# A change to a kernel

A Trainium2 kernel in raw Bass. Each change is traced through the code before it is run; then its result is given, and at the end why.

## The inputs

From the reference program:

~~~python
kernel_name = 'mk_flamingo_gated_d4_seqx_r8_4c2d30'
~~~

The reference program's inputs, by name, type and shape:

~~~text
x: float32 [16, 56, 256]
ctx_512: float32 [16, 1500, 64]
g_xattn: float32 [4]
g_ffn: float32 [4]
L0_xattn_Wq: float32 [256, 256]
L0_xattn_Wkv_expand: float32 [512, 64]
L0_xattn_Wout: float32 [256, 256]
L0_ffn_router_weight: float32 [64, 256]
L0_ffn_router_bias: float32 [64]
L0_ffn_expert_bias: float32 [64, 256]
L1_xattn_Wq: float32 [2048, 256]
L1_xattn_w_kc_q: float32 [16, 128, 192]
L1_xattn_w_kc_kv: float32 [16, 128, 64]
L1_xattn_W_qr: float32 [16, 192, 64]
L1_xattn_W_kr: float32 [16, 64, 64]
L1_xattn_Wo: float32 [256, 2048]
L1_ffn_w_gate: float32 [1024, 256]
L1_ffn_w_up: float32 [1024, 256]
L1_ffn_w_down: float32 [256, 1024]
L2_xattn_Wq: float32 [2048, 256]
L2_xattn_w_kc_q: float32 [16, 128, 192]
L2_xattn_w_kc_kv: float32 [16, 128, 64]
L2_xattn_W_qr: float32 [16, 192, 64]
L2_xattn_W_kr: float32 [16, 64, 64]
L2_xattn_Wo: float32 [256, 2048]
L2_ffn_SU_ug: float32 [256]
L2_ffn_SU_dp: float32 [1024]
L2_ffn_Wscale_ug: float32 [2048]
L2_ffn_Wscale_dp: float32 [256]
L2_ffn_W_up: float32 [1024, 256]
L2_ffn_W_gate: float32 [1024, 256]
L2_ffn_W_down: float32 [256, 1024]
L3_xattn_Wq: float32 [256, 256]
L3_xattn_Wkv_expand: float32 [512, 64]
L3_xattn_Wout: float32 [256, 256]
L3_ffn_router_w: float32 [8, 256]
L3_ffn_w_gate_up: float32 [8, 256, 1024]
L3_ffn_w_down: float32 [8, 512, 256]
L3_ffn_shared_gate_up: float32 [256, 1024]
L3_ffn_shared_down: float32 [512, 256]
~~~

## The kernel

This version passes the check below. Parts that the changes do not touch are left out, as marked.

~~~python
from contextlib import ExitStack
import numpy as np
import concourse.bass as bass
from concourse import mybir
F32 = mybir.dt.float32
F32R = mybir.dt.float32r
BF16 = mybir.dt.bfloat16
ACT = mybir.ActivationFunctionType
ALU = mybir.AluOpType
X = mybir.AxisListType.X
B, S, C = 16, 56, 256
T = B * S
TP = 2 * S
NT = T // TP
HALF = T // 2
CC = C // 128
LK, DC = 1500, 64
NH = 16
HP = NH // 2
HD = C // NH
SK = 64
# ... lines 22 to 30 left out
ROUND = 12582912.0
# ... lines 32 to 79 left out
        at = 0
# ... lines 81 to 111 left out
class Weights:
    def __init__(self, nc, g, stage):
# ... lines 114 to 116 left out
        self.cleared = self.a.sem("cleared")
        self.padded = self.a.sem("padded")
        self.came = self.a.sem("came")
    def put(self, shape, *loads):
        buffer = self.a.sb("", shape)
        self.loads += [(buffer if part is None else part(buffer), src) for part, src in loads]
        return buffer
    def clear(self, pool):
        for part in self.zeros:
            pool.memset(part, 0.0).then_inc(self.cleared, 1)
    def pad(self, engine):
        for part in self.pads:
            engine.memset(part, 0.0).then_inc(self.padded, 1)
    def cleared_all(self, engine):
        if self.zeros:
            engine.wait_ge(self.cleared, len(self.zeros))
# ... lines 133 to 135 left out
    def load(self, sp):
        if self.zeros:
            sp.wait_ge(self.cleared, len(self.zeros))
# ... lines 139 to 153 left out
    for _ in range(count):
        pe.matmul(to, g.ident[:, :], g.ident[:, :], start=True, stop=True)
class Norm:
# ... lines 157 to 208 left out
    def low_tiles(self, dve):
        high, low = self.split
        for t in range(NT):
            at = slice(t * TP, (t + 1) * TP)
            dve.wait_ge(self.xnT_ready, t + 1)
            dve.tensor_tensor(low[:, :, at], self.turned[:, t % 2, 0:2 * TP].rearrange("p (c n) -> p c n", c=CC),
                              high[:, :, at].bitcast(F32), ALU.subtract).then_inc(self.low_ready, 1)
# ... lines 216 to 248 left out
        g, at = self.g, slice(t, t + 1)
# ... lines 250 to 303 left out
def causal_attention(nc, g, d, layer, weights, ahead, later=None, loads=None):
    gate = g.gates[0:TP, layer:layer + 1]
    NP = B // 2
    with ExitStack() as ctx:
# ... lines 308 to 312 left out
        if layer:
            keys, sc = a.sb("keys", [128, 8, 8, SK]), a.sb("scores", [128, 3, NH, SK])
        else:
            place = g.q[:, :, :].rearrange("p j t -> p (j t)")
            keys = place[:, 0:64 * SK].rearrange("p (n h k) -> p n h k", n=8, h=8)
# ... lines 318 to 350 left out
        with nc.Block() as block:
# ... lines 352 to 360 left out
            def _(pool):
# ... lines 362 to 369 left out
                for n in range(2 * B):
# ... lines 371 to 373 left out
                    pool.tensor_tensor(keys[:, n % 8, :, :],
# ... lines 375 to 378 left out
            def _(pe):
# ... lines 380 to 410 left out
                def scores(p):
                    pe.wait_ge(keys_ready, 4 * p + 4)
                    if p >= 2:
                        pe.wait_ge(shifted, p - 1)
                    for c in range(CC):
                        pe.matmul(ps_s[p % 2][:, c, :], identb[:, :], maskb[:, :, :], start=True, stop=False)
                    for e in range(2):
                        b = 2 * p + e
                        for c in range(CC):
                            last = pe.matmul(ps_s[p % 2][64 * e:64 * e + 64, c, :], qT[:, c, b * S:b * S + 64],
                                             keys[:, (4 * p + 2 * e + c) % 8, :, :], start=False, stop=True)
                    last.then_inc(scores_done, 1)
# ... lines 423 to 431 left out
                def output(p):
# ... lines 433 to 435 left out
                    for e in range(2):
                        for j in range(HP):
                            c, r = j // 4, 32 * (j % 4)
                            last = pe.matmul(ps_o[r:r + 32, c * 128 + e * 64:c * 128 + e * 64 + 64],
                                             values[:, 2 * p + e, j, :, :], wT[:, p % 2, j, e * 64:e * 64 + 64],
                                             start=True, stop=True, tile_position=(0, r))
# ... lines 442 to 451 left out
                for p in range(NP + 3):
                    if p < NP:
                        scores(p)
# ... lines 455 to 533 left out
            def _(dve):
# ... lines 535 to 537 left out
                def soft(p):
# ... lines 539 to 544 left out
                    scores = ps_s[p % 2][:, :, :].rearrange("p c (h k) -> p (c h) k", k=SK)
                    step(dve.tensor_reduce(mx[:, u, :], scores, X, ALU.max))
                    dve.tensor_tensor(sc[:, p % 3, :, :], scores, mx[:, u, :].unsqueeze(2).to_broadcast([128, NH, SK]),
# ... lines 548 to 582 left out
def top8_ffn(nc, g, weights, later):
    E = 64
    gate = g.gates[0:TP, 4:5]
    with ExitStack() as ctx:
# ... lines 587 to 600 left out
        part = PlainFold(a, later, range(HP // 2), ps_z, ps_y, ps_t)
# ... lines 602 to 613 left out
        with nc.Block() as block:
# ... lines 615 to 619 left out
            def _(pe):
# ... lines 621 to 625 left out
                for n in range(part.steps):
                    part.tensor_step(pe, n)
                pe.wait_ge(part.a_ready, HP // 2)
# ... lines 629 to 642 left out
            def _(act):
                for n in range(part.steps):
                    part.scalar_step(act, n)
# ... lines 646 to 651 left out
                for half in range(2):
                    act.wait_ge(turned, 4 * half + 4)
                    act.copy(wT[0:E, half, :], ps_t[0:E, half, 0:4 * TP]).then_inc(wT_ready, 1)
# ... lines 655 to 680 left out
def latent_outputs(a, norm):
    return dict(ps=norm.turned, folded=a.sem("folded"), taken=a.sem("folded_taken"))
def out_weights_tensor(pe, f, wkv, wo):
    for j in range(HP):
        if j >= 2:
            pe.wait_ge(f["taken"], j - 1)
        for e in range(2):
            last = pe.matmul(f["ps"][64 * e:64 * e + 64, j % 2, 0:C], wkv[:, 2 * j + e, :], wo[:, 2 * j + e, :],
                             start=True, stop=True)
        last.then_inc(f["folded"], 1)
def out_weights_scalar(act, f, fold):
    for j in range(HP):
        act.wait_ge(f["folded"], j + 1)
        act.copy(fold[:, j, :], f["ps"][:, j % 2, 0:C]).then_inc(f["taken"], 1)
class LatentFirst:
    THIRD = LK // 3
    MAX_ROWS = 32
    def __init__(self, nc, g, d, layer):
        self.d = d
        self.ctx = ExitStack()
        self.a = a = Alloc(nc, self.ctx, f"latent{layer}", g.arena)
        self.raw_came = [a.sem(f"raw_came{u}") for u in range(2)]
        self.rawT_came = [a.sem(f"rawT_came{u}") for u in range(2)]
        self.kA_came = [a.sem(f"kA_came{u}") for u in range(3)]
        self.tables, self.tablesT, self.filled, self.marked, self.roped, self.val_ready, self.product, self.keys_roped, self.high_ready, self.low_ready = (
            a.sem(n) for n in ("tables", "tablesT", "filled", "marked", "roped", "val_ready", "product", "keys_roped", "high_ready", "low_ready"))
    def place(self):
        a = self.a
        self.ropeT = a.sb("ropeT", [128, 2, LK])
        self.rawT = [a.sb("rawT0", [128, 2, LK])]
        self.kA = [a.sb(f"kA{u}", [128, LK], F32R) for u in range(2)]
        self.kB = [a.sb(f"kB{u}", [128, LK], F32R) for u in range(2)]
        self.high = a.sb("high", [128, LK], F32R)
        self.rope = a.sb("rope", [KP, 2, KT, DC])
        self.raw = [a.sb("raw0", [KP, KT, DC])]
        self.turned_half = a.sb("turned_half", [KP, KT, DC])
        self.val = [a.sb("val0", [KP, KT, DC + 1])]
    def part(self, m):
        return slice(m * self.THIRD, (m + 1) * self.THIRD)
    def low(self, p):
        return self.rawT[p % 2][:, 1, :].bitcast(F32R)
    def load_rows(self, sp, b):
        wait_from(sp, self.val_ready, b - 1)
        sp.dma_start(self.raw[b % 2][:, :, :].rearrange("p t e -> p (t e)"),
                     self.d["ctx"].rearrange("b (p n) -> b p n", p=KP)[b]).then_inc(self.raw_came[b % 2], 16)
    def load_columns(self, sp, b):
        p = b // 2
        if p >= 2:
            sp.wait_ge(self.kA_came[(2 * p - 3) % 3], 48 * ((2 * p - 3) // 3 + 1))
        for to, v, at, n in ((0, 0, 0, DC), (0, 1, DC // 2, DC // 2), (DC // 2, 1, 0, DC // 2)):
            sp.dma_start(self.rawT[p % 2][b % 2 * DC + to:b % 2 * DC + to + n, v, :],
                         self.d["ctx_cols"].rearrange("b (p n) -> b p n", p=DC)[b, at:at + n, :]).then_inc(self.rawT_came[p % 2], 16)
    def store_keys(self, sp, b):
# ... lines 734 to 740 stand in the diff
        for b in range(2):
            self.load_columns(sp, b)
            sp.dma_start(self.ropeT[b * DC:b * DC + DC, :, :], self.d["rope_kT"].rearrange("(v p) n -> p v n", v=2)).then_inc(self.tablesT, 16)
        self.load_rows(sp, 0)
        sp.dma_start(self.rope[:, :, :, :], self.d["rope_k"].rearrange("v p (t e) -> p v t e", t=KT)).then_inc(self.tables, 16)
    def store(self, sp):
        for b in range(2):
            self.store_keys(sp, b)
    def fill(self, pool):
# ... lines 750 to 759 stand in the diff
        if m == 0:
            pool.wait_ge(self.tablesT, 32)
            pool.wait_ge(self.rawT_came[p % 2], p // 2 * 96 + 96)
        pool.tensor_tensor(x[:, :, at], x[:, :, at], self.ropeT[:, :, at], ALU.mult).then_inc(self.product, 1)
    def rope_sum(self, pool, p, m):
        at, x = self.part(m), self.rawT[p % 2]
        pool.wait_ge(self.product, 3 * p + m + 1)
        pool.tensor_tensor(x[:, 0, at], x[:, 0, at], x[:, 1, at], ALU.add).then_inc(self.keys_roped, 1)
    def rope_keys(self, pool, p):
        for m in range(3):
            self.rope_product(pool, p, m)
        for m in range(3):
            self.rope_sum(pool, p, m)
    def low_keys(self, pool, p):
        pool.wait_ge(self.high_ready, p + 1)
        pool.tensor_tensor(self.low(p), self.rawT[p % 2][:, 0, :], self.high[:, :].bitcast(F32), ALU.subtract).then_inc(self.low_ready, 1)
    def turn_rows(self, pool, b):
        if b == 0:
            pool.wait_ge(self.tables, 16)
        pool.wait_ge(self.raw_came[b % 2], b // 2 * 16 + 16)
        wait_from(pool, self.val_ready, b)
        for lo, hi in ((0, 32), (32, 0)):
            last = pool.tensor_tensor(self.turned_half[:, :, lo:lo + 32], self.raw[b % 2][:, :, hi:hi + 32], self.rope[:, 1, :, lo:lo + 32], ALU.mult)
        last.then_inc(self.roped, 1)
    def scale_rows(self, pool, b):
        pool.wait_ge(self.roped, 2 * b + 1)
        pool.tensor_tensor(self.raw[b % 2][:, :, :], self.raw[b % 2][:, :, :], self.rope[:, 0, :, :], ALU.mult).then_inc(self.roped, 1)
    def add_rows(self, pool, b):
        pool.wait_ge(self.roped, 2 * b + 2)
        pool.tensor_tensor(self.val[b % 2][:, :, 0:DC], self.raw[b % 2][:, :, :], self.turned_half[:, :, :], ALU.add).then_inc(self.val_ready, 1)
    def rope_rows(self, pool, b):
        self.turn_rows(pool, b)
        self.scale_rows(pool, b)
        self.add_rows(pool, b)
    def high_keys(self, act, p):
        act.wait_ge(self.keys_roped, 3 * p + 3)
        if p:
            act.wait_ge(self.kA_came[(2 * p - 1) % 3], 48 * ((2 * p - 1) // 3 + 1))
            act.wait_ge(self.low_ready, p)
        act.copy(self.high[:, :], self.rawT[p % 2][:, 0, :]).then_inc(self.high_ready, 1)
def plain_weights(nc, g, d):
    w = Weights(nc, g, "q1_w")
    both = lambda name, n: [d[name].rearrange("r (j e i) -> r j e i", j=HP, e=2)[:, :, e, :] for e in range(2)]
    w.wqrT = w.put([128, HP, DQ], *((lambda v, e=e: v[64 * e:64 * e + 64, :, :], both("L1_wqrT", DQ)[e]) for e in range(2)))
    w.wkrT = w.put([128, HP, 2, DC], *((lambda v, e=e: v[64 * e:64 * e + 64, :, e, :], both("L1_wkrT", DC)[e]) for e in range(2)))
    w.zeros = [w.wkrT]
    w.wcqT = w.put([DQ // 2, 2, NH, HK], (None, d["L1_wcqT"].rearrange("i (u h k) -> i u h k", u=2, h=NH)))
    w.wq = w.put([128, NH, C], (None, d["L1_wq"].rearrange("k (h n) -> k h n", h=NH)))
    w.wkv = w.put([128, NH, DC], (None, d["L1_wkv"].rearrange("k (h n) -> k h n", h=NH)))
    w.wo = w.put([128, NH, C], (None, d["L1_wo"].rearrange("k (h n) -> k h n", h=NH)))
    w.a_out = w.a.sb("a", [128, HP, CC, 2, DC])
    return w
class PlainFold:
# ... lines 813 to 950 left out
def queries_roped(nc, g, d, q, fold, w, first):
# ... lines 952 to 955 left out
    with ExitStack() as ctx:
# ... lines 957 to 960 left out
        G = a.sb("G", [128, CC, 2, NH * LO], F32R)
# ... lines 962 to 980 left out
        with nc.Block() as block:
# ... lines 982 to 992 left out
            def _(pe):
                for n in range(3 * QUADS):
# ... lines 995 to 997 left out
                    for v in range(2):
                        to = ps_q[:, 0, n % 2, v * 128:(v + 1) * 128]
                        if t == 1:
                            for r in range(2):
                                last = pe.matmul(to[64 * r:64 * r + 64, :], flat(v, slice(n * 128 + 64 * r, n * 128 + 64 * r + 64)),
                                                 wkrT[:, 2 * k + r, :, :], start=True, stop=True, tile_position=(0, 64 * r))
# ... lines 1004 to 1020 left out
                def wide(n):
# ... lines 1022 to 1024 left out
                    for v in range(2):
                        for c in range(CC):
                            at, x = (3 * k + t) * 128, slice(h * HALF, (h + 1) * HALF)
                            to, high, low = ps_g[:, n % 2, v, 0:HALF], G[:, c, v, at:at + 128], Gl[k][:, c, v, t * 128:(t + 1) * 128]
                            pe.matmul(to, high, xh[:, c, x], start=(c == 0), stop=False)
                            pe.matmul(to, high, xl[:, c, x], start=False, stop=False)
                            last = pe.matmul(to, low, xh[:, c, x], start=False, stop=(c == CC - 1))
                        last.then_inc(u_done, 1)
                def narrow(n):
# ... lines 1034 to 1036 left out
                    for v in range(2):
                        pe.wait_ge(u_ready, 2 * n + v + 1)
                        for e, bank, first, final in (((0, 0, v == 0, v == 1), (1, 0, v == 0, False)), ((1, 0, False, v == 1), (0, 1, v == 0, False)),
                                                      ((0, 1, False, v == 1), (1, 1, v == 0, v == 1)))[t]:
                            last = pe.matmul(ps_q[64 * e:64 * e + 64, group % 2, bank, 0:HALF], z[:, 3 * k + t, v, e, :], ur[:, n % BUF, 2 * v, :],
                                             start=first, stop=final, tile_position=(0, 64 * e))
# ... lines 1043 to 1056 left out
                for h in range(NH):
                    act.wait_ge(g_done, h + 1)
                    act.copy(G[:, :, :, h * LO:(h + 1) * LO],
                             ps_g[:, h // 2 % 2, h % 2, 0:CC * DQ].rearrange("p (c v n) -> p c v n", c=CC, v=2)).then_inc(g_ready, 1)
                out_weights_scalar(act, f, fold)
                norm.scalar_tiles(act)
                for group in range(2 * QUADS):
                    k, h = group // 2, group % 2
                    if group == 5:
                        first.high_keys(act, 0)
                    for bank in range(2):
                        act.wait_ge(q_done, 3 * group + 2 + bank)
                        act.copy(q[:, 2 * k + bank, h * HALF:(h + 1) * HALF], ps_q[:, group % 2, bank, 0:HALF]).then_inc(q_taken, 1)
            @block.vector
            def _(dve):
                norm.all_moments(dve)
                for h in range(NH):
                    if h == 6:
                        norm.scale_all(dve)
                    dve.wait_ge(g_ready, h + 1)
                    dve.tensor_tensor(Gl[h // 4][:, :, :, h % 4 * LO:(h % 4 + 1) * LO],
                                      ps_g[:, h // 2 % 2, h % 2, 0:CC * DQ].rearrange("p (c v n) -> p c v n", c=CC, v=2),
                                      G[:, :, :, h * LO:(h + 1) * LO].bitcast(F32), ALU.subtract).then_inc(g_low, 1)
                norm.low_tiles(dve)
                dve.wait_ge(came_o, 48)
                for n in range(NU):
                    dve.wait_ge(u_done, 2 * n + 2)
                    if n >= BUF:
                        dve.wait_ge(q_done, n - BUF + 1)
                    for i, (source, table) in enumerate(((0, 0), (1, 1), (1, 2), (0, 3))):
                        dve.tensor_tensor(ur[:, n % BUF, i, :].rearrange("p (b s) -> p b s", s=S),
                                          ps_g[:, n % 2, source, 0:HALF].rearrange("p (b s) -> p b s", s=S),
                                          rope[:, table, n % 3, :].unsqueeze(1).to_broadcast([128, B // 2, S]),
                                          ALU.mult).then_inc(u_scaled, 1)
            @block.gpsimd
            def _(pool):
                for n in range(NU):
                    for v in range(2):
                        pool.wait_ge(u_scaled, 4 * n + 2 * v + 2)
                        pool.tensor_tensor(ur[:, n % BUF, 2 * v, :], ur[:, n % BUF, 2 * v, :], ur[:, n % BUF, 2 * v + 1, :], ALU.add).then_inc(u_ready, 1)
                    if n == 1:
                        pool.wait_ge(f["folded"], HP)
                        first.fill(pool)
                    if 4 <= n < 7:
                        first.rope_product(pool, 0, n - 4)
                    if 7 <= n < 10:
                        first.rope_sum(pool, 0, n - 7)
                    if n == 10:
                        first.turn_rows(pool, 0)
                    if n == 11:
                        first.scale_rows(pool, 0)
                    if n == 12:
                        first.add_rows(pool, 0)
                    if n == 17:
# ... lines 1111 to 1117 stand in the diff
    NX = 3 * QTL
    THIRD, MAX_ROWS = n.THIRD, n.MAX_ROWS
    NPAIR = B // 2
    LAST = QTL - 1
    def queries_of(c, r):
        return (c % 2 * GH + (c // 2 * 128 + r)) if c < LAST else r // 64 * GH + LAST * 64
    with ExitStack() as ctx:
        a = Alloc(nc, ctx, f"latent{layer}", g.arena)
        ctx.callback(n.ctx.close)
        n.rawT.append(a.sb("rawT1", [128, 2, LK]))
        n.kA.append(a.sb("kA2", [128, LK], F32R))
        n.kB.append(a.sb("kB2", [128, LK], F32R))
        n.raw.append(a.sb("raw1", [KP, KT, DC]))
        n.val.append(a.sb("val1", [KP, KT, DC + 1]))
        kA, kB, val = n.kA, n.kB, n.val
        qh = [a.sb(f"qh{u}", [128, GH], F32R) for u in range(2)]
        qA = [a.sb(f"qA{u}", [128, G8], F32R) for u in range(3)]
        ql = [a.sb(f"ql{u}", [128, GH], F32R) for u in range(2)]
        qB = [a.sb(f"qB{u}", [128, G8], F32R) for u in range(2)]
        w = [nc.alloc_sbuf_tensor_at(f"latent{layer}_w{u}", [KP, G8], F32, offset=g.xnT_at + 4 * G8 * u) for u in range(2)]
        w += [a.sb(f"w{u}", [KP, G8]) for u in range(2, ROUND)]
        mask = nc.alloc_sbuf_tensor_at(f"latent{layer}_mask", [MAX_ROWS, QTL, 128], F32, offset=g.xn_at)
        mx = a.sb("mx", [128, 2, MAX_ROWS])
        rec = a.sb("rec", [128, QTL])
        osb = a.sb("osb", [128, QTL, DC])
        if magnitudes is not None:
            PIECES = 2 * B
            PIECE = FF * C // (16 * PIECES)
            lanes = [nc.alloc_sbuf_tensor_at(f"latent{layer}_lanes{u}", [48, 1 + PIECE], F32, offset=g.xn_at + 4 * (QTL * 128 + u * (PIECE + 8)))
                     for u in range(2)]
            lanes_came = [a.sem(f"lanes_came{u}") for u in range(2)]
            lanes_summed = a.sem("lanes_summed")
        psW = a.ps("psW", [128, 3, 512])
        psS = a.ps("psS", [128, 2, 2, 512])
        psO = a.ps("psO", [128, 512])
        sums = psO[:, 0:QTL * (DC + 1)].rearrange("p (c n) -> p c n", n=DC + 1)
        spare = psS[:, :, :, :].rearrange("p u h n -> p (u h) n")
        qA_came = [a.sem(f"qA_came{u}") for u in range(3)]
        qB_came = [a.sem(f"qB_came{u}") for u in range(2)]
        names = ("mask_came", "cleared", "qh_ready", "ql_ready", "max_scores", "max_ready", "maxima_ready", "max_turned", "row_ready",
# ... lines 1158 to 1163 stand in the diff
            @block.sync
            def _(sp):
                def store_queries(b):
                    u = b % 3
                    sp.wait_ge(qh_ready, b + 1)
                    for e in range(2):
                        for r in range(2):
                            sp.dma_start(qA[u][r * 64:r * 64 + 64, e * GH:(e + 1) * GH].bitcast(F32),
                                         qh[b % 2][e * 64:e * 64 + 64, :].bitcast(F32)).then_inc(qA_came[u], 16)
                def store_low_queries(b):
# ... lines 1174 to 1180 stand in the diff
                    sp.dma_start(lanes[m % 2][:, 1:1 + PIECE], d["L1_lanes"][:, m * PIECE:(m + 1) * PIECE]).then_inc(lanes_came[m % 2], 16)
                store_queries(0)
                store_queries(1)
                sp.dma_start(mask[:, :, :], d["max_mask"].rearrange("p (c n) -> p c n", n=128)).then_inc(mask_came, 16)
                store_low_queries(0)
                n.load_columns(sp, 2)
                n.load_columns(sp, 3)
                n.load_rows(sp, 1)
                for b in range(B - 1):
                    if magnitudes is not None:
                        load_magnitudes(2 * b)
                        load_magnitudes(2 * b + 1)
                    store_low_queries(b + 1)
                    if b + 2 < B:
                        wait_from(sp, scores_done, b * KT)
                        n.store_keys(sp, b + 2)
                        n.load_rows(sp, b + 2)
                        store_queries(b + 2)
                    if b % 2 == 0 and b // 2 + 2 < NPAIR:
                        n.load_columns(sp, b + 4)
                        n.load_columns(sp, b + 5)
                if magnitudes is not None:
                    load_magnitudes(PIECES - 2)
                    load_magnitudes(PIECES - 1)
            @block.gpsimd
            def _(pool):
                def low_queries(b):
                    pool.wait_ge(qh_ready, b + 1)
                    if b >= 2:
                        pool.wait_ge(qB_came[b % 2], 32 * (b // 2))
                    pool.tensor_tensor(ql[b % 2][:, :].rearrange("p (j s) -> p j s", s=S), q[:, :, b * S:(b + 1) * S],
                                       qh[b % 2][:, :].bitcast(F32).rearrange("p (j s) -> p j s", s=S), ALU.subtract).then_inc(ql_ready, 1)
                pool.memset(mx[:, :, :], 0.0).then_inc(cleared, 1)
# ... lines 1214 to 1223 stand in the diff
                n.rope_keys(pool, 1)
                for b in range(B - 1):
                    n.turn_rows(pool, b + 1)
                    n.scale_rows(pool, b + 1)
                    wait_from(pool, av_done, b * KT // 2)
                    n.add_rows(pool, b + 1)
                    if b == 0:
                        n.low_keys(pool, 1)
                    if b + 2 < B:
                        low_queries(b + 2)
                    if b % 2 == 1 and (b + 3) // 2 < NPAIR:
                        n.rope_keys(pool, (b + 3) // 2)
                        n.low_keys(pool, (b + 3) // 2)
            @block.tensor
            def _(pe):
                def score_for_max(b, x, alone=False):
                    u, j, m = b % 3, x // 3, x % 3
                    if x == 0:
# ... lines 1242 to 1249 stand in the diff
                def scores(b, t):
                    u = b % 3
                    if t == 0:
                        pe.wait_ge(row_ready, b + 1)
                        pe.wait_ge(n.kA_came[u], keys_here(b))
                        pe.wait_ge(qB_came[b % 2], 32 * (b // 2) + 32)
                    if t >= 2:
                        pe.wait_ge(exp_done, b * KT + t - 1)
                    to, at = psS[0:KP, t % 2, :, :], slice(t * KP, (t + 1) * KP)
                    for h in range(2):
                        pe.matmul(to[:, h, 0:GH], kA[u][:, at], qA[u][:, h * GH:(h + 1) * GH], start=True, stop=False)
                        last = pe.matmul(to[:, h, 0:GH], kB[u][:, at], qB[b % 2][:, h * GH:(h + 1) * GH], start=False, stop=True)
                    last.then_inc(scores_done, 1)
                def attend(b, t):
                    pe.wait_ge(exp_done, b * KT + t + 1)
                    if t == 0:
                        pe.wait_ge(n.val_ready, b + 1)
                        wait_from(pe, o_ready, b)
                    for c in range(QTL):
                        for r in range(0, 128, 64):
                            last = pe.matmul(sums[r:r + 64, c, :], w[t % ROUND][:, queries_of(c, r):queries_of(c, r) + 64], val[b % 2][:, t, :],
                                             start=(t == 0 and c == 0), stop=(t == KT - 1), tile_position=(0, r), skip_group_check=True)
                    if t % 2:
                        last.then_inc(av_done, 1)
                def turn_output(b):
                    pe.wait_ge(o_ready, b + 1)
                    for c in range(0, LAST, 2):
                        pe.transpose(psW[:, 0, c * 64:c * 64 + 128], osb[:, c:c + 2, :].rearrange("p c n -> p (c n)"), g.ident[:, :])
                    for e in range(2):
                        last = pe.matmul(psW[e * 64:e * 64 + 64, 0, LAST * 64:GH], osb[:, LAST, :], g.ident[:, e * 64:e * 64 + 64],
                                         start=True, stop=True, tile_position=(0, e * 64))
                    last.then_inc(out_turned, 1)
                keep_busy(pe, g, psO[:, 0:128], 18)
                pe.wait_ge(cleared, 6)
                for x in range(NX):
                    score_for_max(0, x, alone=True)
                turn_maxima(0)
                for b in range(B):
# ... lines 1288 to 1307 stand in the diff
            def _(act):
                def high_queries(b):
                    if b >= 2:
                        act.wait_ge(qA_came[(b - 2) % 3], 64 * set_turn(b - 2))
                        act.wait_ge(ql_ready, b - 1)
                    act.copy(qh[b % 2][:, :].rearrange("p (j s) -> p j s", s=S), q[:, :, b * S:(b + 1) * S]).then_inc(qh_ready, 1)
                def take_output(b):
                    act.wait_ge(out_turned, b + 1)
                    act.copy(q[:, :, b * S:(b + 1) * S], psW[:, 0, 0:GH].rearrange("p (j s) -> p j s", s=S)).then_inc(out_taken, 1)
                def exp(b, t):
                    act.wait_ge(scores_done, b * KT + t + 1)
                    wait_from(act, av_done, (b * KT + t - ROUND) // 2 + 1)
                    act.activation(w[t % ROUND][:, :].rearrange("p (h n) -> p h n", h=2), psS[0:KP, t % 2, :, 0:GH], ACT.Exp).then_inc(exp_done, 1)
                high_queries(0)
                high_queries(1)
                for b in range(B):
                    for t in range(KT):
                        exp(b, t)
                        if t == ROUND - 1:
                            if b:
                                take_output(b - 1)
                            if b + 2 < B:
                                high_queries(b + 2)
                        if b + 3 < B and (t == KT - 1 and b % 2 == 1 or t == ROUND - 1 and b == 0):
                            n.high_keys(act, (b + 3) // 2)
                take_output(B - 1)
            @block.vector
            def _(dve):
                def maximum(b, x, alone=False):
                    j, m = x // 3, x % 3
                    bank = (spare if alone and j % 2 else psW)[:, m, :]
                    dve.wait_ge(max_scores, b * NX + x + 1)
                    dve.tensor_reduce(bank[:, THIRD + j:THIRD + j + 1], bank[:, 0:THIRD], mybir.AxisListType.X, ALU.max).then_inc(max_ready, 1)
                def maxima(b, alone=False):
                    dve.wait_ge(max_ready, b * NX + NX)
                    if alone:
                        dve.tensor_reduce(mx[:, b % 2, 1:QTL:2], spare[:, 0:3, THIRD + 1:THIRD + QTL:2].rearrange("p m j -> p j m"),
                                          mybir.AxisListType.X, ALU.max)
                    step = 2 if alone else 1
                    dve.tensor_reduce(mx[:, b % 2, 0:QTL:step], psW[:, 0:3, THIRD:THIRD + QTL:step].rearrange("p m j -> p j m"),
                                      mybir.AxisListType.X, ALU.max).then_inc(maxima_ready, 1)
                def take_maxima(b):
                    dve.wait_ge(max_turned, b + 1)
# ... lines 1351 to 1357 stand in the diff
                    dve.reciprocal(rec[:, :], sums[:, :, DC]).then_inc(rec_ready, 1)
                    dve.wait_ge(rec_ready, b + 1)
                    wait_from(dve, out_turned, b)
                    dve.tensor_tensor(osb[:, :, :], sums[:, :, 0:DC], rec[:, :].unsqueeze(2).to_broadcast([128, QTL, DC]), ALU.mult).then_inc(o_ready, 1)
                def sum_magnitudes(m):
                    dve.wait_ge(lanes_came[m % 2], 16 * (m // 2 + 1))
                    dve.wait_ge(lanes_summed, m + 1)
                    dve.tensor_reduce(lanes[(m + 1) % 2][:, 0:1] if m + 1 < PIECES else magnitudes, lanes[m % 2][:, :], X, ALU.add,
                                      apply_absolute_value=True).then_inc(lanes_summed, 1)
                if magnitudes is not None:
                    dve.memset(lanes[0][:, 0:1], 0.0).then_inc(lanes_summed, 1)
                dve.wait_ge(cleared, 6)
                for x in range(NX):
                    maximum(0, x, alone=True)
                maxima(0, alone=True)
# ... lines 1373 to 1382 stand in the diff
                    if magnitudes is not None:
                        sum_magnitudes(2 * b)
                        sum_magnitudes(2 * b + 1)
                normalise(B - 1)
def latent_output(nc, g, layer, q, fold, ahead):
    gate = g.gates[0:TP, layer:layer + 1]
    with ExitStack() as ctx:
        a = Alloc(nc, ctx, f"out{layer}", g.arena)
        ps = a.ps("ps", [128, 2, 512])
        ps_w = a.ps("ps_w", [128, 512])
        y_done, x_done, stats_done = a.sem("y_done"), a.sem("x_done"), a.sem("stats_done")
        norm = Norm(nc, a, g)
        with nc.Block() as block:
            @block.sync
            def _(sp):
                ahead.load(sp)
                ahead.wait(sp)
            @block.gpsimd
            def _(pool):
                ahead.early_gpsimd(pool)
            @block.tensor
            def _(pe):
                for t in range(NT):
                    if t >= 2:
                        pe.wait_ge(x_done, t - 1)
                    for j in range(HP):
                        last = pe.matmul(ps[0:TP, t % 2, 0:C], q[:, j, t * TP:(t + 1) * TP], fold[:, j, :],
                                         start=(j == 0), stop=(j == HP - 1))
                    last.then_inc(y_done, 1)
                    if t >= 2:
                        norm.tensor_tile(pe, t - 2)
                    ahead.early_tensor(pe, t, ps_w)
                pe.wait_ge(norm.xn_ready, NT - 2)
                keep_busy(pe, g, ps_w[:, 0:128], 8)
                norm.tensor_tile(pe, NT - 2)
                keep_busy(pe, g, ps_w[:, 0:128], 4)
                norm.tensor_tile(pe, NT - 1)
            @block.scalar
            def _(act):
                for t in range(NT):
                    norm.root_tile(act, t)
                    if t >= 2:
                        norm.scalar_tile(act, t - 2)
                    ahead.early_scalar(act, t)
                norm.scalar_tile(act, NT - 2)
                norm.scalar_tile(act, NT - 1)
            @block.vector
            def _(dve):
                for t in range(NT):
                    dve.wait_ge(y_done, t + 1)
                    dve.scalar_tensor_tensor(out=g.x[:, t, :], in0=ps[0:TP, t % 2, 0:C], scalar=gate, in1=g.x[:, t, :],
                                             op0=ALU.mult, op1=ALU.add).then_inc(x_done, 1)
                    take_moments(dve, g, t, x_done, t + 1, stats_done).then_inc(norm.mv_ready, 1)
# ... lines 1436 to 1444 left out
    ahead = following(nc, g, d)
# ... lines 1446 to 1457 left out
class TernaryWeights(Weights):
    def __init__(self, nc, g, d):
# ... lines 1460 to 1462 left out
        self.part = self.put([48, 3], (None, d["lanes"]))
# ... lines 1464 to 1474 left out
        self.filled, self.sums_ready, self.summed = a.sem("filled"), a.sem("sums_ready"), a.sem("summed")
        self.clipped, self.w_ready, self.chain = a.sem("clipped"), a.sem("w_ready"), a.sem("w_chain")
        self.step = None
    def early_gpsimd(self, pool):
        pool.memset(self.onesm[:, :], 1.0).then_inc(self.filled, 1)
        pool.memset(self.unround[:, :], -ROUND).then_inc(self.filled, 1)
        pool.tensor_copy(self.identb[:, :], self.g.ident[:, :]).then_inc(self.filled, 1)
    def early_tensor(self, pe, t, ps):
        if t == 3:
            pe.wait_ge(self.filled, 3)
            pe.wait_ge(self.sums_ready, 1)
            pe.matmul(ps[:, 0:3], self.onesm[0:48, :], self.part[:, :], start=True, stop=True).then_inc(self.summed, 1)
    def early_vector(self, dve, t, ps):
        step = self.step = self.step or Chain(dve, self.chain)
        if t == 2:
            self.wait(dve)
            dve.tensor_scalar(self.part[:, :], self.part[:, :], self.g.magnitudes[:, :], None, ALU.mult).then_inc(self.sums_ready, 1)
# ... lines 1492 to 1496 left out
        if 3 <= t < 6:
            m = t - 3
            step(dve.tensor_scalar(self.wf[:, m, :], self.wf[:, m, :], self.rws[:, m:m + 1], 1.0, ALU.mult, ALU.min))
            dve.tensor_scalar(self.wf[:, m, :], self.wf[:, m, :], -1.0, ROUND, ALU.max, ALU.add).then_inc(self.clipped, 1)
    def early_scalar(self, act, t):
        if 3 <= t < 6:
            m = t - 3
            act.wait_ge(self.filled, 3)
            act.wait_ge(self.clipped, m + 1)
            act.activation(self.wb[:, m, :], self.wf[:, m, :], ACT.Identity, bias=self.unround[:, 0:1]).then_inc(self.w_ready, 1)
def ternary_ffn(nc, g, w, ahead):
    NF = FF // 128
    NPX = NT // 2
    with ExitStack() as ctx:
# ... lines 1511 to 1534 left out
        with nc.Block() as block:
# ... lines 1536 to 1688 left out
            def _(dve):
                step = Chain(dve, chain)
                def rows(p):
# ... lines 1692 to 1702 left out
                    dve.tensor_scalar(xs[:, at, :], xs[:, at, :], -128.0, ROUND, ALU.max, ALU.add).then_inc(x_clipped, 1)
# ... lines 1704 to 1729 left out
                def clip(t):
                    u = t % 2
                    dve.wait_ge(y_taken, t + 1)
                    dve.tensor_scalar(ys[:, u, :], ys[:, u, :], -128.0, ROUND, ALU.max, ALU.add).then_inc(y_clipped, 1)
# ... lines 1734 to 1752 left out
class HadamardWeights(Weights):
    def __init__(self, nc, g, d):
# ... lines 1755 to 1766 left out
        self.high = [a.sb(f"w{v}_high", [128, CC, FF], F32R) for v in ("g", "u")]
        self.low = [a.sb(f"w{v}_low", [128, CC, FF], F32R) for v in ("g", "u")]
        self.w_high, self.w_low, self.scaled = a.sem("w_high"), a.sem("w_low"), a.sem("scaled")
    def cols(self, part):
        v, u = part % 2, part // 2
# ... lines 1772 to 1776 left out
    def early_scalar(self, act, t):
        if 3 <= t < 7:
            v, w, cols = self.cols(t - 3)
            self.wait(act)
            act.copy(self.high[v][:, :, cols], w[:, :, cols]).then_inc(self.w_high, 1)
    def early_vector(self, dve, t, ps):
# ... lines 1783 to 1791 left out
        if 3 <= t < 7:
            v, w, cols = self.cols(t - 3)
            dve.wait_ge(self.w_high, t - 2)
            dve.tensor_tensor(self.low[v][:, :, cols], w[:, :, cols], self.high[v][:, :, cols].bitcast(F32), ALU.subtract).then_inc(self.w_low, 1)
def hadamard_ffn(nc, g, weights, ahead):
    gate = g.gates[0:TP, 6:7]
    NF = FF // 128
    with ExitStack() as ctx:
        a = Alloc(nc, ctx, "ffn2", g.arena)
        had256, had128, sc_ug, sc_dp, wd = weights.had256, weights.had128, weights.sc_ug, weights.sc_dp, weights.wd
        high, low = weights.high, weights.low
# ... lines 1803 to 1814 left out
        with nc.Block() as block:
# ... lines 1816 to 1823 left out
            def _(pe):
# ... lines 1825 to 1833 left out
                for n in range(2 * NF):
# ... lines 1835 to 1839 left out
                    for v, (ps, done) in enumerate(((ps_g, g_done), (ps_u, u_done))):
                        for c in range(CC):
                            for w, x in ((high[v], xh), (high[v], xl), (low[v], xh)):
                                last = pe.matmul(ps[:, n % 2, 0:HALF], w[:, c, m * 128:(m + 1) * 128], x[:, c, h * HALF:(h + 1) * HALF],
                                                 start=(c == 0 and w is high[v] and x is xh), stop=(c == CC - 1 and w is low[v]))
# ... lines 1845 to 1909 left out
    w.before = w.put([TP, TP], (None, d["before"]))
# ... lines 1911 to 1920 left out
def experts_ffn(nc, g, d, weights, out):
    F4 = F3 // 128
    gate = g.gates[0:TP, 7:8]
    with ExitStack() as ctx:
        a = Alloc(nc, ctx, "ffn3", g.arena)
        rw, later, before, numbers, wsgu, wsdn = weights.rw, weights.later, weights.before, weights.numbers, weights.wsgu, weights.wsdn
# ... lines 1927 to 1951 left out
        (wdn_came, cleared, zero_stored, l_done, top_ready, sg_ready, xs_ready, own_ready, places_done,
         slots_ready, scattered, first_came, rest_came, g_done, u_done, s_ready, h_ready, turned, xT_ready, gate_done, up_done,
         silu_done, inner_ready, inner_turned, innerT_ready, down_done, y_ready, y_stored, o_done, x_done, chain) = (
            a.sem(n) for n in ("wdn_came", "cleared", "zero_stored", "l_done", "top_ready", "sg_ready",
# ... lines 1956 to 1964 left out
        with nc.Block() as block:
            @block.sync
            def _(sp):
                sp.wait_ge(cleared, 2)
# ... lines 1969 to 1982 left out
            def _(pool):
                pool.memset(ones[:, :], 1.0).then_inc(cleared, 1)
                pool.memset(rows[:, :, :], 0.0).then_inc(cleared, 1)
# ... lines 1986 to 1996 left out
            def _(pe):
# ... lines 1998 to 2014 left out
                pe.wait_ge(cleared, 1)
# ... lines 2016 to 2110 left out
            def _(dve):
# ... lines 2112 to 2140 left out
                step(dve.tensor_scalar(tiles[:, :], tiles[:, :], ROUND, -ROUND, ALU.add, ALU.add))
# ... lines 2142 to 2227 left out
        ahead = experts_weights(nc, g, d)
        causal_attention(nc, g, d, 3, w, ahead, Nothing, loads=lambda sp: load_experts(g, d, sp))
# ... lines 2230 to 2284 left out
~~~

## The check

Each version is built for the chip and then run in the instruction-level simulator with its race detector on. The run must end, and the outputs must be finite and agree with the reference within bounds. A version can fail by a data race, a semaphore race, a deadlock, NaN or inf, wrong values, a read of memory that it has not written, or a refusal by the build. The simulator fills memory that was never written with NaN and refuses most reads of bytes that still belong to an earlier tile. The race detector takes semaphore waits and drains, with what follows from them, as order. Queue order serves between TensorE's matmuls and transposes, except in the row-tile case below; on another engine it does not order a compute instruction's write after an earlier compute instruction's read, whatever the distance. It also counts as data races, when nothing orders them, two engines on one PSUM bank and 32-partition quadrant, reads included; two matmuls from different row tiles of one tiling mode into one bank and quadrant; and two Pool instructions in which different Q7 cores both read or both write the same 16 partitions, the cores being counted from each operand's start partition. A wait on an engine's compute instruction covers its earlier compute instructions. Most reads of SBUF or PSUM bytes last written under another tensor's name are refused, padding included.

## Change 1, to the kernel above

~~~diff
--- before.py
+++ after.py
@@ -734,7 +734,7 @@
         u, at = b % 3, b % 2 * DC
         sp.wait_ge(self.high_ready, b // 2 + 1)
         sp.dma_start(self.kA[u][0:64, :].bitcast(F32), self.high[at:at + DC, :].bitcast(F32)).then_inc(self.kA_came[u], 16)
-        sp.dma_start(self.kB[u][0:64, :].bitcast(F32), self.high[at:at + DC, :].bitcast(F32)).then_inc(self.kA_came[u], 16)
+        sp.dma_start(self.kB[u][64:128, :].bitcast(F32), self.high[at:at + DC, :].bitcast(F32)).then_inc(self.kA_came[u], 16)
         sp.wait_ge(self.low_ready, b // 2 + 1)
         sp.dma_start(self.kA[u][64:128, :].bitcast(F32), self.low(b // 2)[at:at + DC, :].bitcast(F32)).then_inc(self.kA_came[u], 16)
     def load(self, sp):
@@ -750,10 +750,10 @@
         pool.memset(self.val[0][:, :, DC:DC + 1], 1.0).then_inc(self.filled, 1)
         pool.wait_ge(self.filled, 1)
         for u in range(2):
-            pool.memset(self.kB[u][64:128, :].bitcast(F32), 0.0).then_inc(self.filled, 1)
+            pool.memset(self.kB[u][0:64, :].bitcast(F32), 0.0).then_inc(self.filled, 1)
         pool.wait_ge(self.filled, 3)
         for u in range(2):
-            pool.memset(self.kB[u][64:64 + self.MAX_ROWS, :].bitcast(F32), 1.0).then_inc(self.marked, 1)
+            pool.memset(self.kB[u][0:self.MAX_ROWS, :].bitcast(F32), 1.0).then_inc(self.marked, 1)
         pool.wait_ge(self.marked, 2)
     def rope_product(self, pool, p, m):
         at, x = self.part(m), self.rawT[p % 2]
@@ -1111,7 +1111,7 @@
                         first.low_keys(pool, 0)
 def latent_attention(nc, g, d, layer, q, n, magnitudes=None):
     ROUND = KT // 2
-    AFTER = ((2, 2, 2, 2, 1, 1), (2, 2, 2, 2, 2, 1))
+    AROUND = ((2, 2, 0, 2, 0, 2, 2), (2, 2, 0, 2, 0, 2, 3))
     G8 = NH * S
     GH = G8 // 2
     QTL = G8 // 128
@@ -1158,6 +1158,7 @@
                  "scores_done", "exp_done", "av_done", "rec_ready", "o_ready", "out_turned", "out_taken")
         (mask_came, cleared, qh_ready, ql_ready, max_scores, max_ready, maxima_ready, max_turned, row_ready,
          scores_done, exp_done, av_done, rec_ready, o_ready, out_turned, out_taken) = (a.sem(n) for n in names)
+        upper = lambda v: v.bitcast(BF16).rearrange("p (n two) -> p n two", two=2)[:, :, 1]
         set_turn = lambda b: b // 3 + 1
         keys_here = lambda b: 48 * set_turn(b)
         with nc.Block() as block:
@@ -1174,7 +1175,7 @@
                     sp.wait_ge(ql_ready, b + 1)
                     wait_from(sp, scores_done, (b - 1) * KT)
                     for e in range(2):
-                        sp.dma_start(qB[b % 2][0:64, e * GH:(e + 1) * GH].bitcast(F32),
+                        sp.dma_start(qB[b % 2][64:128, e * GH:(e + 1) * GH].bitcast(F32),
                                      ql[b % 2][e * 64:e * 64 + 64, :].bitcast(F32)).then_inc(qB_came[b % 2], 16)
                 def load_magnitudes(m):
                     sp.wait_ge(lanes_summed, max(m, 1))
@@ -1214,10 +1215,10 @@
                 pool.memset(val[1][:, :, DC:DC + 1], 1.0).then_inc(cleared, 1)
                 pool.wait_ge(cleared, 2)
                 for u in range(2):
-                    pool.memset(qB[u][64:128, :].bitcast(F32), 0.0).then_inc(cleared, 1)
-                pool.memset(kB[2][64:128, :].bitcast(F32), 0.0).then_inc(cleared, 1)
+                    pool.memset(qB[u][0:64, :].bitcast(F32), 0.0).then_inc(cleared, 1)
+                pool.memset(kB[2][0:64, :].bitcast(F32), 0.0).then_inc(cleared, 1)
                 pool.wait_ge(cleared, 5)
-                pool.memset(kB[2][64:64 + MAX_ROWS, :].bitcast(F32), 1.0).then_inc(cleared, 1)
+                pool.memset(kB[2][0:MAX_ROWS, :].bitcast(F32), 1.0).then_inc(cleared, 1)
                 pool.wait_ge(cleared, 6)
                 low_queries(0)
                 low_queries(1)
@@ -1242,8 +1243,9 @@
                         pe.wait_ge(n.kA_came[u], keys_here(b))
                         pe.wait_ge(qA_came[u], 64 * set_turn(b))
                     wait_from(pe, max_ready, b * NX + x - (5 if alone else 2))
-                    pe.matmul((spare if alone and j % 2 else psW)[:, m, 0:THIRD], qA[u][:, j * 128:(j + 1) * 128], kA[u][:, n.part(m)],
-                              start=True, stop=True).then_inc(max_scores, 1)
+                    row, keys = x % 2 * 64, (kA, kB)[x % 2][u]
+                    pe.matmul((spare if alone and j % 2 else psW)[:, m, 0:THIRD], upper(qA[u][row:row + 64, j * 128:(j + 1) * 128]), upper(keys[row:row + 64, n.part(m)]),
+                              start=True, stop=True, tile_position=(row, 0)).then_inc(max_scores, 1)
                 def turn_maxima(b):
                     pe.wait_ge(maxima_ready, b + 1)
                     pe.transpose(psW[0:MAX_ROWS, 0, 0:128], mx[:, b % 2, :], g.ident[:, :]).then_inc(max_turned, 1)
@@ -1288,20 +1290,21 @@
                     ahead = b + 1 < B
                     x = 0
                     for half in range(2):
-                        for i in range(ROUND):
-                            scores(b, half * ROUND + i)
-                            for _ in range(AFTER[half][i] if ahead else 0):
-                                if x == sum(AFTER[0]):
+                        for i in range(ROUND + 1):
+                            for _ in range(AROUND[half][i] if ahead else 0):
+                                if x == 12:
                                     wait_from(pe, out_taken, b)
                                 score_for_max(b + 1, x)
                                 x += 1
+                            if i < ROUND:
+                                scores(b, half * ROUND + i)
                         for i in range(ROUND):
                             attend(b, half * ROUND + i)
-                            if i == 0 and half == 0 and b:
+                            if i == 2 and half == 0 and b:
                                 if ahead:
                                     pe.wait_ge(max_ready, (b + 1) * NX + x)
                                 turn_output(b - 1)
-                            if i == 0 and half == 1 and ahead:
+                            if i == 2 and half == 1 and ahead:
                                 turn_maxima(b + 1)
                 turn_output(B - 1)
             @block.scalar
@@ -1351,7 +1354,7 @@
                     dve.wait_ge(cleared, 6)
                     dve.wait_ge(mask_came, 16)
                     wait_from(dve, scores_done, (b - 1) * KT)
-                    dve.tensor_tensor(qB[b % 2][64:64 + MAX_ROWS, :].rearrange("p (c n) -> p c n", n=128),
+                    dve.tensor_tensor(qB[b % 2][0:MAX_ROWS, :].rearrange("p (c n) -> p c n", n=128),
                                       psW[0:MAX_ROWS, 0, 0:128].unsqueeze(1).to_broadcast([MAX_ROWS, QTL, 128]), mask[:, :, :], ALU.mult).then_inc(row_ready, 1)
                 def normalise(b):
                     dve.wait_ge(av_done, (b + 1) * KT // 2)
@@ -1373,10 +1376,13 @@
                 take_maxima(0)
                 for b in range(B):
                     ahead = b + 1 < B
+                    if ahead:
+                        for x in range(4):
+                            maximum(b + 1, x)
                     if b:
                         normalise(b - 1)
                     if ahead:
-                        for x in range(NX):
+                        for x in range(4, NX):
                             maximum(b + 1, x)
                         maxima(b + 1)
                         take_maxima(b + 1)
~~~

### Trace

1. The hunks, in order.
- `store_keys`: the second copy of the high keys goes to `kB[u][64:128]` instead of `[0:64]`.
- `fill`: `kB[0..1]` zeros go to partitions 0:64 and ones to 0:32.
- `AFTER` (2x6) becomes `AROUND` (2x7).
- New lambda `upper`: the upper bf16 half of each fp32 word, step 2.
- `store_low_queries`: `qB` rows 64:128.
- Pool: zeros of `qB` and `kB[2]` in rows 0:64, ones of `kB[2]` in 0:32.
- `score_for_max`: K=64, row tile 0 or 64 by x parity, bf16 operands, keys from `kA` or `kB`, output still `psW`/`spare` bank m.
- PE loop: score_for_max calls now stand before `scores` of the same i; the out_taken wait is at x == 12; the turns move to i == 2.
- `take_maxima` writes `qB[0:32]`.
- DVE loop: four maxima move ahead of `normalise(b - 1)`.

2. The swapped halves. `scores` adds `kA·qA` and `kB·qB`. `kA` is [high; low] and `qA` is [qh; qh], since `store_queries` writes both r. Now `kB` is [ones in 0:32, zeros to 64; high] and `qB` is [row, zeros; ql]. Does any half mismatch? The product is high·ql + ones·row as before; the DMA rows 64:128 and memset rows 0:64 are disjoint, and the memset pairs keep `wait_ge(self.filled, 3)` and `wait_ge(cleared, 5)`. `take_maxima` still waits `cleared, 6` before writing `qB[0:32]`. The layout is consistent.

3. The new operands of `score_for_max`. Even x: `qA[0:64]` with `kA[0:64]`, both high. Odd x: `qA[64:128]` with `kB[64:128]`, both high again. The `kB` DMA is one of the three counted in `48 * set_turn(b)`, so the wait on `kA_came` covers it. Truncation to bf16 moves the maximum by a small fraction, and the same row enters numerator and denominator, so values survive. Operand start partitions match `tile_position=(row, 0)`.

4. Do two row tiles meet in one bank? x and x+3 share bank m and have opposite parity. The call for x+3 waits `max_ready` of b*NX + x+1, so `maximum` of x is over, and that itself waited on the matmul x. In the alone pass x and x+6 share a bank and the wait is x+6-5 = x+1. This closes.

5. Counts. G8 = 896, QTL = 7, NX = 21. `AROUND[0]` sums to 2+2+0+2+0+2+2 = 10 and `AROUND[1]` to 11, so 21 in all. `x == 12` does not equal the first sum of 10; x = 10 and 11 use banks 1 and 2, and x = 12 is the first return to bank 0, where `turn_output` wrote. The wait for `out_taken` is therefore early enough there. Before `turn_output`, `max_ready` (b+1)*21 + 10 covers x = 9, the last user of bank 0.

6. Can it deadlock? In PE batch b, x = 0..3 come in i = 0 and 1, before anything needs `normalise(b-1)`. DVE takes maxima 0..3, then `normalise(b-1)`, which needs `av_done` 6b (all of batch b-1) and `out_turned` b-1 (from the previous batch). x = 7 needs maximum 4, behind that normalise; nothing there waits on x = 7. `attend(b, 0)` then finds `o_ready` b. `turn_output(b-1)` at i = 2 comes before ACT needs it: `take_output` sits after exp(b, 5), whose scores are already issued. The keys and queries of b+1, now wanted before `scores(b, 0)`, come from sync loop b-1, whose needs (`high_queries(b+1)` at t = 5, high keys issued by b-1) belong to earlier batches. No cycle is found.

7. The move also takes away a wait. In the old order `scores(b, 0)` came first in the batch, with `pe.wait_ge(row_ready, b + 1)`, and only then `score_for_max(b + 1, 0)`. Now x = 0 comes ahead of it. What does x = 0 overwrite? j = 0, m = 0: `psW[:, 0, 0:THIRD]`, bank 0, all four quadrants. Bank 0, partitions 0:32, columns 0:128 hold the output of `turn_maxima(b)`, which DVE reads in `take_maxima(b)` through `psW[0:MAX_ROWS, 0, 0:128]`; only that instruction's end raises `row_ready` to b+1.

8. First trip, b = 0. PE runs `turn_maxima(0)` and enters the loop with half 0, i = 0, `AROUND[0][0]` = 2. `score_for_max(1, 0)` waits `kA_came[1]` ≥ 48, `qA_came[1]` ≥ 64 and `max_ready` ≥ 21 + 0 - 2 = 19. The last already holds, since `turn_maxima(0)` followed `maxima_ready`, itself after 21 maxima. The first two come from `store_keys(1)` and `store_queries(1)`, which depend on nothing in `take_maxima(0)`. So the matmul may write bank 0 as DVE reads it.

9. Could another path order them? DVE's own wait is `max_turned` ≥ 1, which orders the read after the transpose, not the next matmul after the read. x = 1 has the same kind of wait (20). The first wait that implies the read is `row_ready` in `scores(0, 0)`, two matmuls later. All lines of `score_for_max`, `turn_maxima` and the loop head are printed. A write after an earlier read on another engine needs a semaphore; there is none.

10. Middle trip, b = 7. `turn_maxima(7)` was issued in batch 6, half 1, i = 2. Then come attends 3 to 5, which wait on `exp_done`; those exponentials hang on the scores of batch 6, not on `row_ready` 8. `score_for_max(8, 0)` waits `max_ready` ≥ 166, met before the transpose. The sync path for the keys of 8 goes through `lanes_summed` from an earlier DVE trip, at most after `take_maxima(6)`. So it is unordered here too, though with more time between. At b = 15 `ahead` is false and no such call is made.

11. The Trainium skill's PSUM page says that a TensorE write and a VectorE read on the same bank and quadrant at once raise `PSUM_COLLISION`, and that the hardware does not arbitrate. On b = 0 the two follow the same transpose almost at once, so overwritten maxima are possible as well, but the missing order holds on every schedule.

12. Weighing: the layout swap, row tiles, counts and queue cycle all close. The unordered access is `score_for_max(1, 0)` against `take_maxima(0)` on `psW` bank 0, partitions 0:32, from the first trip. The forecast is a data race report there, ahead of any wrong value.

Verdict before the run: it fails with a data race (chance of passing: 4 in 100).

### Result

The version failed with a data race.

~~~text
PsumBankConflict: PSUM bank conflict (core 0): DVE READ(latent1_psW) and the earlier PE WRITE(latent1_psW) both use PSUM bank 0, partitions 0-31, and nothing orders them: the earlier instruction is PE instruction #573 and engine DVE is only synchronized with PE instructions through #572.
Prior Instruction I-2461 :  PE Matmult wait:S[latent1_max_ready]>=19 out=[dt.float32@latent1_psW_set:[[1536, 128], [1, 500]]] in=[dt.bfloat16@latent1_kA1_48_1336_set+1:[[3000, 64], [2, 500]], dt.bfloat16@latent1_qA1_66_1721_set+1:[[1792, 64], [2, 128]]] start_tensor_calc=True stop_tensor_calc=True tile_size=(64, 128) tile_position=(0, 0)  update:S[latent1_max_scores]++1
Current Instruction I-7887 : DVE TensorTensor wait:S[latent1_mask_came]>=16 out=[dt.float32r@latent1_qB0_70_1725_set:[[896, 32], [1, 896]]] in=[dt.float32@latent1_psW_set:[[1536, 32], [0, 7], [1, 128]], dt.float32@latent1_mask_1733_set:[[896, 32], [1, 896]]] op=AluOpType.mult  update:S[latent1_row_ready]++1
  F
~~~

## Trying a fix

Step 8 found it: PE #573, the `latent1_psW` write waiting for `latent1_max_ready` 19, is `score_for_max(1, 0)`. The DVE read in I-7887 is `take_maxima(0)`, synchronized only through PE #572. A `row_ready` wait must precede each later batch's x = 0.

~~~diff
--- before.py
+++ after.py
@@ -1243,4 +1243,6 @@
                         pe.wait_ge(n.kA_came[u], keys_here(b))
                         pe.wait_ge(qA_came[u], 64 * set_turn(b))
+                        if b:
+                            pe.wait_ge(row_ready, b)
                     wait_from(pe, max_ready, b * NX + x - (5 if alone else 2))
                     row, keys = x % 2 * 64, (kA, kB)[x % 2][u]
~~~

For `score_for_max(b + 1, 0)` the new wait asks `row_ready` for b + 1, raised when `take_maxima(b)` ends. Its transpose is already queued, and its `scores_done` count belongs to earlier batches, so no cycle arises. The alone pass has b = 0 and skips it. Banks 1 and 2 are covered by `maxima_ready`. What remains is a hidden fault, or the bf16 maxima moving values too far. Chance of passing: 89 in 100.

The patched version passed the check.

The pass confirms that the missing order was the fault and that the forecast's fears of a second fault or bad bf16 maxima did not come true in the simulator; the patched version was not run on a chip. The wait cures the fault. PE gives up the overlap of x = 0 with DVE's read, while row tiles and swapped halves stay. The same wait could stand in the PE loop, before x = 0.

## Why change 1 failed

The check counts a PE write and a DVE read on one PSUM bank and quadrant as a race unless semaphore waits or drains order them. Before the change, `scores(b, 0)` with `pe.wait_ge(row_ready, b + 1)` opened each batch, ahead of every `score_for_max(b + 1, x)`. The Trainium skill's PSUM page adds that the hardware does not arbitrate such a pair, but raises `PSUM_COLLISION`, and that a colliding read can return wrong data.

The trace in hindsight. Steps 7 to 9 decided it, and they hold: the moved calls lose the `row_ready` wait on the first trip. Recounts agree: 10 + 11 = 21 calls, 8·21 - 2 = 166, and x = 12 as the first return to bank 0. Steps 4 to 6 and 8 to 10 lean on the left-out body of `wait_from`; the message confirms its value for step 8. Steps 6 and 10 also take KT as 12, a value left out but matching the six entries in each row of `AFTER`. The patched version, which keeps the layout swap, row tiles and queue order, settles the doubts of steps 2 to 6 for the simulator.

To carry over. When a change moves PE calls ahead of one that waits on a semaphore, list every PSUM bank those calls write and check that the lost wait was not what ordered them after another engine's read or write of that bank in the same quadrant.
